# First full version of a hand-synchronised kernel: 16-head attention with rotary and ALiBi, post-layernorm, and a top-2 mixture-of-experts FFN, software-pipelined over 16 batches

A Trainium2 kernel in raw Bass, reviewed for correctness before it was run.

## The reference

~~~python
import numpy as np
import jax
import jax.numpy as jnp
def _softmax(x, axis=-1):
    return jax.nn.softmax(x, axis=axis)
def _gelu(x):
    return jax.nn.gelu(x, approximate=True)
def _silu(x):
    return jax.nn.silu(x)
def _sigmoid(x):
    return jax.nn.sigmoid(x)
def _layernorm(x, axis=-1, eps=1e-05):
    m = jnp.mean(x, axis=axis, keepdims=True)
    v = jnp.var(x, axis=axis, keepdims=True)
    return (x - m) / jnp.sqrt(v + eps)
def _scatter_add(tgt, idx, src, axis=0):
    return tgt.at[idx].add(src)
def _segment_sum(src, seg, n):
    return jax.ops.segment_sum(src, seg, n)
kernel_name = 'mk_seq_postln_d1_jaxref_r4_88f30e'
def setup_inputs(seed: int=0):
    np.random.seed(seed)
    _w = jnp.asarray
    def _L0_attn_setup():
        import jax, jax.numpy as jnp
        import numpy as np
        import math
        DIM = 256
        NUM_HEADS = 16
        HEAD_DIM = DIM // NUM_HEADS
        MAX_BIAS = 8.0
        SCALE = HEAD_DIM ** (-0.5)
        def _alibi_slopes(n):
            def pow2(n):
                start = 2.0 ** (-2.0 ** (-(math.log2(n) - 3)))
                return [start * start ** i for i in range(n)]
            if math.log2(n).is_integer():
                return pow2(n)
            c = 2 ** math.floor(math.log2(n))
            return pow2(c) + _alibi_slopes(2 * c)[0::2][:n - c]
        def _rotate_half(t):
            t1, t2 = jnp.split(t, 2, axis=-1)
            return jnp.concatenate([-t2, t1], axis=-1)
        key = jax.random.key(seed)
        k1, k2, k3, k4 = jax.random.split(key, 4)
        B, N, C = (2, 512, DIM)
        x = jax.random.normal(k1, (B, N, C), dtype=jnp.float32)
        qkv_w = jax.random.normal(k2, (3 * C, C), dtype=jnp.float32) * C ** (-0.5)
        proj_w = jax.random.normal(k3, (C, C), dtype=jnp.float32) * C ** (-0.5)
        proj_b = jax.random.normal(k4, (C,), dtype=jnp.float32) * 0.01
        slopes = jnp.asarray(np.array(_alibi_slopes(NUM_HEADS), dtype=np.float32))
        return {'x': x, 'qkv_w': qkv_w, 'proj_w': proj_w, 'proj_b': proj_b, 'slopes': slopes}
    _L0_attn_in = _L0_attn_setup()
    def _L0_ffn_setup():
        import jax, jax.numpy as jnp
        import numpy as np
        E = 8
        K = 2
        key = jax.random.key(seed)
        ks = jax.random.split(key, 8)
        B, T, d = (4, 512, 256)
        h = 4 * d // E
        s = 0.02
        X = jax.random.normal(ks[0], (B, T, d), jnp.float32)
        routing_W = jax.random.normal(ks[1], (E, d), jnp.float32) * s
        expert_bias = jnp.zeros((E,), jnp.float32)
        sW1 = jax.random.normal(ks[2], (d, h), jnp.float32) * s
        sb1 = jnp.zeros((h,), jnp.float32)
        sW2 = jax.random.normal(ks[3], (h, d), jnp.float32) * s
        sb2 = jnp.zeros((d,), jnp.float32)
        rW1 = jax.random.normal(ks[4], (E, d, h), jnp.float32) * s
        rb1 = jnp.zeros((E, h), jnp.float32)
        rW2 = jax.random.normal(ks[5], (E, h, d), jnp.float32) * s
        rb2 = jnp.zeros((E, d), jnp.float32)
        return dict(X=X, routing_W=routing_W, expert_bias=expert_bias, sW1=sW1, sb1=sb1, sW2=sW2, sb2=sb2, rW1=rW1, rb1=rb1, rW2=rW2, rb2=rb2)
    _L0_ffn_in = _L0_ffn_setup()
    _d = {'L0_attn_x': _L0_attn_in['x'], 'L0_attn_qkv_w': _L0_attn_in['qkv_w'], 'L0_attn_proj_w': _L0_attn_in['proj_w'], 'L0_attn_proj_b': _L0_attn_in['proj_b'], 'L0_attn_slopes': _L0_attn_in['slopes'], 'L0_ffn_routing_W': _L0_ffn_in['routing_W'], 'L0_ffn_expert_bias': _L0_ffn_in['expert_bias'], 'L0_ffn_sW1': _L0_ffn_in['sW1'], 'L0_ffn_sb1': _L0_ffn_in['sb1'], 'L0_ffn_sW2': _L0_ffn_in['sW2'], 'L0_ffn_sb2': _L0_ffn_in['sb2'], 'L0_ffn_rW1': _L0_ffn_in['rW1'], 'L0_ffn_rb1': _L0_ffn_in['rb1'], 'L0_ffn_rW2': _L0_ffn_in['rW2'], 'L0_ffn_rb2': _L0_ffn_in['rb2']}
    _x0 = _d['L0_attn_x']
    _d['L0_attn_x'] = jax.random.normal(jax.random.fold_in(jax.random.key(seed), 1), (16, 512, 256), dtype=_x0.dtype)
    del _x0
    return _d
def reference(L0_attn_x, L0_attn_qkv_w, L0_attn_proj_w, L0_attn_proj_b, L0_attn_slopes, L0_ffn_routing_W, L0_ffn_expert_bias, L0_ffn_sW1, L0_ffn_sb1, L0_ffn_sW2, L0_ffn_sb2, L0_ffn_rW1, L0_ffn_rb1, L0_ffn_rW2, L0_ffn_rb2):
    def _L0_attn_ref(x, qkv_w, proj_w, proj_b, slopes):
        import jax, jax.numpy as jnp
        import numpy as np
        import math
        DIM = 256
        NUM_HEADS = 16
        HEAD_DIM = DIM // NUM_HEADS
        MAX_BIAS = 8.0
        SCALE = HEAD_DIM ** (-0.5)
        def _alibi_slopes(n):
            def pow2(n):
                start = 2.0 ** (-2.0 ** (-(math.log2(n) - 3)))
                return [start * start ** i for i in range(n)]
            if math.log2(n).is_integer():
                return pow2(n)
            c = 2 ** math.floor(math.log2(n))
            return pow2(c) + _alibi_slopes(2 * c)[0::2][:n - c]
        def _rotate_half(t):
            t1, t2 = jnp.split(t, 2, axis=-1)
            return jnp.concatenate([-t2, t1], axis=-1)
        B, N, C = x.shape
        H, D = (NUM_HEADS, HEAD_DIM)
        qkv = (x @ qkv_w.T).reshape(B, N, 3, H, D).transpose(2, 0, 3, 1, 4)
        q, k, v = (qkv[0], qkv[1], qkv[2])
        inv_freq = 1.0 / 10000.0 ** (jnp.arange(0, D, 2, dtype=jnp.float32) / D)
        freqs = jnp.arange(N, dtype=jnp.float32)[:, None] * inv_freq[None, :]
        sin = jnp.tile(jnp.sin(freqs), (1, 2))
        cos = jnp.tile(jnp.cos(freqs), (1, 2))
        q = q * cos + _rotate_half(q) * sin
        k = k * cos + _rotate_half(k) * sin
        attn = jnp.einsum('bhqd,bhkd->bhqk', q, k) * SCALE
        pos = jnp.arange(N, dtype=jnp.float32)
        diff = pos[None, :] - pos[:, None]
        diff = jnp.where(diff > 0, 0.0, diff)
        alibi = diff[None, :, :] * slopes[:, None, None] * MAX_BIAS
        attn = attn + alibi[None]
        w = jax.nn.softmax(attn, axis=-1)
        out = jnp.einsum('bhqk,bhkd->bhqd', w, v)
        out = out.transpose(0, 2, 1, 3).reshape(B, N, C)
        return out @ proj_w.T + proj_b
    def _L0_ffn_ref(X, routing_W, expert_bias, sW1, sb1, sW2, sb2, rW1, rb1, rW2, rb2):
        import jax, jax.numpy as jnp
        import numpy as np
        E = 8
        K = 2
        B, T, d = X.shape
        shared = jax.nn.silu(X @ sW1 + sb1) @ sW2 + sb2
        logits = jnp.einsum('btd,ed->bte', X, routing_W) + expert_bias
        activation = jnp.sqrt(jax.nn.softplus(logits))
        top_vals, top_idx = jax.lax.top_k(activation, K)
        combine = jnp.sum(jax.nn.one_hot(top_idx, E, dtype=X.dtype) * top_vals[..., None], axis=-2)
        Xf = X.reshape(-1, d)
        cf = combine.reshape(-1, E)
        hdn = jax.nn.silu(jnp.einsum('nd,edh->enh', Xf, rW1) + rb1[:, None, :])
        y = jnp.einsum('enh,ehd->end', hdn, rW2) + rb2[:, None, :]
        routed = jnp.einsum('ne,end->nd', cf, y).reshape(B, T, d)
        return shared + routed
    x = L0_attn_x
    x = _layernorm(x + _L0_attn_ref(x, L0_attn_qkv_w, L0_attn_proj_w, L0_attn_proj_b, L0_attn_slopes), axis=-1)
    x = _layernorm(x + _L0_ffn_ref(x, L0_ffn_routing_W, L0_ffn_expert_bias, L0_ffn_sW1, L0_ffn_sb1, L0_ffn_sW2, L0_ffn_sb2, L0_ffn_rW1, L0_ffn_rb1, L0_ffn_rW2, L0_ffn_rb2), axis=-1)
    return x
_drawn_inputs = setup_inputs
def setup_inputs(seed=0):
    import zlib
    import numpy as np
    out = dict(_drawn_inputs(seed))
    spreads = {'L0_ffn_expert_bias': (0.0, 0.1),
     'L0_ffn_sb1': (0.0, 0.732),
     'L0_ffn_sb2': (0.0, 0.1),
     'L0_ffn_rb1': (0.0, 0.501),
     'L0_ffn_rb2': (0.0, 0.1)}
    factors = {'L0_attn_proj_b': 4.119}
    for name, (base, spread) in spreads.items():
        noise = np.random.default_rng([zlib.crc32(name.encode()), seed]).standard_normal(out[name].shape)
        drawn = base * np.exp(spread * noise) if base else spread * noise
        out[name] = jnp.asarray(drawn.astype(out[name].dtype))
    for name, factor in factors.items():
        out[name] = (out[name] * factor).astype(out[name].dtype)
    return out
~~~

## The kernel

A first version; none has passed the check yet.

The kernel runs the whole layer for 16 batches in one raw Bass program, with a small `Queues` helper that records each engine's instructions and turns returned tokens into semaphore waits. Scores are computed twice: once to get row maxima, and once transposed to feed the exponential. Q and K are split into three bf16 parts, and the ALiBi terms and maxima ride in extra contraction rows. A slot plan interleaves the next batch's QKV work and the previous batch's projection, routing and expert jobs between attention tiles, so that TensorE stays busy.

~~~python
from contextlib import ExitStack
import numpy as np
import concourse.bass as bass
from concourse import mybir
ALU = mybir.AluOpType
ACT = mybir.ActivationFunctionType
F32 = mybir.dt.float32
BF16 = mybir.dt.bfloat16
AX = mybir.AxisListType.X
NB, T, C = 16, 512, 256
H, D = 16, 16
E = 8
LAG = 28
PVLAG = 6
NTILE = NB * 64
ROWS = 116
EPS = 1e-5
QPART = (0, 0, 1, 1, 0, 2)
KPART = (0, 1, 0, 1, 2, 0)
class Queues:
    def __init__(self, nc, ctx):
        self.nc, self.ctx = nc, ctx
        self.sems, self.count = {}, {}
        self.todo = {e: [] for e in ("tensor", "vector", "scalar", "gpsimd", "sync")}
    def put(self, engine, fn, waits=(), sem=None, inc=1):
        if sem is not None and sem not in self.sems:
            self.sems[sem] = self.ctx.enter_context(self.nc.semaphore(sem))
            self.count[sem] = 0
        self.todo[engine].append((tuple(w for w in waits if w is not None), fn, sem, inc))
        if sem is None:
            return None
        self.count[sem] += inc
        return (sem, self.count[sem])
    def run(self, engine, eng):
        passed = {}
        for waits, fn, sem, inc in self.todo[engine]:
            for name, value in waits:
                if passed.get(name, 0) < value:
                    eng.wait_ge(self.sems[name], value)
                    passed[name] = value
            if fn is None:
                continue
            ins = fn(eng)
            if sem is not None:
                ins.then_inc(self.sems[sem], inc)
def build(nc, A, out):
    with ExitStack() as ctx:
        _build(nc, ctx, A, out)
def _build(nc, ctx, A, out):
    def sb(name, shape, dt=F32):
        return ctx.enter_context(nc.sbuf_tensor(name, shape, dt))
    def ps(name, shape, dt=F32):
        return ctx.enter_context(nc.psum_tensor(name, shape, dt))
    def dr(name, shape, dt):
        return nc.dram_tensor(name, shape, dt, kind="Internal").ap()
    q = Queues(nc, ctx)
    def pe(fn, *w, s=None):
        return q.put("tensor", fn, w, s)
    def dve(fn, *w, s=None):
        return q.put("vector", fn, w, s)
    def act(fn, *w, s=None):
        return q.put("scalar", fn, w, s)
    def pool(fn, *w, s=None):
        return q.put("gpsimd", fn, w, s)
    def dma(dst, src, *w, s, by="sync"):
        return q.put(by, lambda e: e.dma_start(dst, src), w, s, 16)
    qa = [sb(f"qa{i}", [128, 8, T], BF16) for i in range(3)]
    ka = [sb(f"ka{i}", [128, 8, T], BF16) for i in range(3)]
    ee = sb("ee", [128, 3, 4, T])
    vv = [sb(f"vv{i}", [128, 4, H, 32]) for i in range(2)]
    xT = sb("xT", [128, 2, T])
    wqkv = sb("wqkv", [128, 2, 768])
    wp = sb("wp", [128, 4, C])
    w1 = sb("w1", [128, 9, 2, 128])
    w2 = sb("w2", [128, 9, C])
    rw = sb("rw", [128, 2, E])
    b1 = sb("b1", [128, 9])
    hb1 = sb("hb1", [128, 9])
    ebb = sb("ebb", [128, 4, E])
    sb2 = sb("sb2", [128, C])
    rb2 = sb("rb2", [24, C])
    rb2p = sb("rb2p", [24, 3, C], BF16)
    rope = sb("rope", [128, 2, T])
    raw = sb("raw", [128, T])
    sh = sb("sh", [128, T])
    parts = [sb(f"parts{i}", [128, 3, T], BF16) for i in range(2)]
    idf = sb("idf", [128, 128])
    idb = sb("idb", [128, 128], BF16)
    tri = sb("tri", [128, 2, 128], BF16)
    mA = sb("mA", [128, 3, H, 128], BF16)
    mB = sb("mB", [128, 2, H, 128], BF16)
    sl = sb("sl", [128, H])
    slp = sb("slp", [128, 3, H])
    slq = sb("slq", [128, 3, H], BF16)
    negm = sb("negm", [128, 8, 4])
    mp = sb("mp", [128, 8, 2, 4], BF16)
    mrow = sb("mrow", [8, 4, 128], BF16)
    pvs = sb("pvs", [128, 4, T])
    rb = sb("rb", [128, 4, T])
    sc = sb("sc", [128, 64])
    scr = sb("scr", [128, 64])
    z = sb("z", [128, 4, C])
    x1 = sb("x1", [128, 4, C])
    x1T = sb("x1T", [128, 2, T])
    st = sb("st", [128, 2, 4, 6])
    mv = sb("mv", [128, 2, 4, 2])
    ve = sb("ve", [128, 2, 4])
    rs = sb("rs", [128, 2, 4])
    half = sb("half", [128, 2, 32])
    rr = sb("rr", [128, 12, 4, E])
    rm = sb("rm", [128, 4, 4])
    wkey = sb("wkey", [128, 4, E])
    cp = sb("cp", [128, 4, 3, E], BF16)
    cT = sb("cT", [24, T], BF16)
    sel = sb("sel", [24, E, 128], BF16)
    th = sb("th", [128, T])
    cf = sb("cf", [128, T])
    hs = [sb(f"hs{i}", [128, T]) for i in range(2)]
    pS = [ps(f"pS{i}", [128, T]) for i in range(2)]
    pT = [ps(f"pT{i}", [128, T]) for i in range(2)]
    pV = ps("pV", [128, T])
    pG = ps("pG", [128, T])
    pD = [ps(f"pD{i}", [128, 2, C]) for i in range(2)]
    pGb = pG[:, :].bitcast(BF16)
    d_part = [dr(f"d_part{i}", [2, 3, H, D, T], BF16) for i in range(2)]
    d_bias = dr("d_bias", [2, 3, 3, H, T], BF16)
    d_m = dr("d_m", [NB * H, 2, T], BF16)
    d_sum = [dr(f"d_sum{i}", [4, 4, T], F32) for i in range(2)]
    d_rec = [dr(f"d_rec{i}", [4, 4, T], F32) for i in range(2)]
    l_qkv = dma(wqkv[:, :, :], A["qkv_wT"].rearrange("(c p) n -> p c n", p=128), s="l_qkv")
    def load_xT(b, *w):
        return dma(xT[:, :, :], A["xT"].rearrange("(c p) n -> p c n", p=128)[:, :, b * T:(b + 1) * T], *w, s="l_xT")
    def load_x(b, *w):
        return dma(z[:, :, :], A["x"][b].rearrange("(t p) c -> p t c", p=128), *w, s="l_x")
    xT_in = load_xT(0)
    dma(rope[:, 0, :], A["k_cos"], s="l_rope")
    l_rope = dma(rope[:, 1, :], A["k_sin"], s="l_rope")
    dma(sl[:, :], A["slopes"].rearrange("(a h) -> a h", a=1).broadcast_to([128, H]), s="l_sl", by="scalar")
    l_sl = dma(tri[:, :, :], A["k_tri"], s="l_sl", by="scalar")
    pos = ee[:, 0, 0, 0:384]
    slc = sb("slc", [128, 1])
    dma(pos, A["k_pos"], s="l_pos", by="scalar")
    s_ap = A["slopes"].rearrange("(h a) -> h a", a=1)
    l_pos = None
    for h in range(H):
        l_pos = dma(slc[8 * h:8 * h + 8, :], s_ap[h:h + 1, :].broadcast_to([8, 1]), s="l_pos", by="scalar")
    l_ind = None
    for i in range(3):
        for h in range(8):
            dma(qa[i][96:105, h, :], A["k_qind"], s="l_ind", by="scalar")
            l_ind = dma(ka[i][105:116, h, :], A["k_kind"], s="l_ind", by="scalar")
    l_id = None
    for t_, n_ in ((idb[:, :], "k_idb"), (idf[:, :], "k_idf")):
        l_id = dma(t_, A[n_], s="l_id")
    x_in = load_x(0)
    dma(wp[:, :, :], A["wp"], s="l_w")
    dma(w1[:, :, :, :], A["w1"], s="l_w")
    dma(w2[:, :, :], A["w2"], s="l_w")
    dma(rw[:, :, :], A["rwT"].rearrange("(c p) e -> p c e", p=128), s="l_w")
    dma(b1[:, :], A["b1"], s="l_w")
    dma(sb2[:, :], A["sb2"].rearrange("(a c) -> a c", a=1).broadcast_to([128, C]), s="l_w")
    for t in range(4):
        dma(ebb[:, t, :], A["eb"].rearrange("(a c) -> a c", a=1).broadcast_to([128, E]), s="l_w")
    for p in range(3):
        dma(rb2[8 * p:8 * p + 8, :], A["rb2"], s="l_w")
    dma(sel[:, :, :], A["k_sel"], s="l_w")
    l_w = dma(wkey[:, :, :], A["k_key"], s="l_w")
    def link(fn, *w):
        return dve(fn, *w, s="s_link")
    ones = [dve(lambda e, i=i: e.memset(vv[i][:, :, :, 16:32], 1.0), s="s_set") for i in range(2)][-1]
    k = link(lambda e: e.tensor_scalar(slp[:, 0, :], sl[:, :], -32.0, None, ALU.mult), l_sl)
    k = link(lambda e: e.tensor_copy(slq[:, 0, :], slp[:, 0, :]), k)
    k = link(lambda e: e.tensor_tensor(slp[:, 1, :], slp[:, 0, :], slq[:, 0, :], ALU.subtract), k)
    k = link(lambda e: e.tensor_copy(slq[:, 1, :], slp[:, 1, :]), k)
    k = link(lambda e: e.tensor_tensor(slq[:, 2, :], slp[:, 1, :], slq[:, 1, :], ALU.subtract), k)
    def spread(dst, m, p):
        v = tri[:, m, :].rearrange("p (a j) -> p a j", a=1).broadcast_to([128, H, 128])
        c = slq[:, p, :].rearrange("p (h a) -> p h a", a=1).broadcast_to([128, H, 128])
        return dve(lambda e: e.tensor_tensor(dst, v, c, ALU.mult), k, s="s_set")
    for p in range(3):
        spread(mA[:, p, :, :], 1, p)
    for p in range(2):
        spread(mB[:, p, :, :], 0, p)
    pv_ = ee[:, 1, 0, 0:384]
    pb = parts[0]
    g0 = link(lambda e: e.tensor_scalar(pv_, pos, slc[:, 0:1], 32.0, ALU.mult, ALU.mult), l_pos)
    g1 = link(lambda e: e.tensor_copy(pb[:, 0, 0:384], pv_), g0)
    g2 = link(lambda e: e.tensor_tensor(pv_, pv_, pb[:, 0, 0:384], ALU.subtract), g1)
    g3 = link(lambda e: e.tensor_copy(pb[:, 1, 0:384], pv_), g2)
    g4 = link(lambda e: e.tensor_tensor(pb[:, 2, 0:384], pv_, pb[:, 1, 0:384], ALU.subtract), g3)
    b_w = None
    for p in range(3):
        for side in range(2):
            for r in range(3):
                b_w = dma(d_bias[side, r, p].rearrange("h (c e) -> (h c) e", c=8),
                          pb[:, p, (side * 3 + r) * 64:(side * 3 + r + 1) * 64], g4, s="b_w")
    l_bias = None
    def bias_rows(k_, *w):
        hs_ = slice((k_ % 2) * 8, (k_ % 2) * 8 + 8)
        dma(ka[k_ % 3][96:105, :, :], d_bias[0].rearrange("r p h t -> (r p) h t")[:, hs_, :], b_w, *w,
            s=f"qk_in{k_ % 3}")
        return dma(qa[k_ % 3][105:114, :, :], d_bias[1].rearrange("r p h t -> (r p) h t")[:, hs_, :], b_w, *w,
                   s=f"qk_in{k_ % 3}")
    dve(lambda e: e.memset(half[:, 0, :], -0.5), s="s_set")
    s_half = dve(lambda e: e.memset(half[:, 1, :], 0.5), s="s_set")
    k = link(lambda e: e.tensor_scalar(hb1[:, :], b1[:, :], 0.5, None, ALU.mult), l_w)
    k = link(lambda e: e.tensor_scalar(rb2[:, :], rb2[:, :], 2.0, None, ALU.mult), k)
    k = link(lambda e: e.tensor_copy(rb2p[:, 0, :], rb2[:, :]), k)
    k = link(lambda e: e.tensor_tensor(rb2[:, :], rb2[:, :], rb2p[:, 0, :], ALU.subtract), k)
    k = link(lambda e: e.tensor_copy(rb2p[:, 1, :], rb2[:, :]), k)
    k = link(lambda e: e.tensor_tensor(rb2p[:, 2, :], rb2[:, :], rb2p[:, 1, :], ALU.subtract), k)
    s_const = dve(lambda e: e.tensor_copy(rm[:, 0, :], half[:, 0, 0:4]), k, s="s_set")
    g_free = [None]
    last = {"raw": None, "sh": None, "parts": [b_w, None], "n": 0}
    v_ready = {}
    st_done = {}
    x1_state = {}
    SWAP = [(i // 16) * 16 + (i % 16 + 8) % 16 for i in range(32)]
    def qk_tile(b, half_, side):
        col = side * 256 + half_ * 128
        for c in range(2):
            t = pe(lambda e, c=c: e.matmul(pG[:, :], wqkv[:, c, col:col + 128], xT[:, c, :], start=(c == 0),
                                           stop=(c == 1)),
                   l_qkv, xT_in_of[b], g_free[0], s="s_g" if c else None)
        i = last["n"] % 2
        last["n"] += 1
        unit = 2 * b + half_
        r = act(lambda e: e.copy(raw[:, :], pG[:, :]), t, last["raw"], s="s_raw")
        g_free[0] = r
        s_ = dve(lambda e: e.stream_shuffle(sh[:, :], raw[:, :], SWAP), r, last["sh"], s="s_sh")
        P = parts[i]
        a = pool(lambda e: e.tensor_tensor(raw[:, :], raw[:, :], rope[:, 0, :], ALU.mult), s_, l_rope, s="s_rope")
        a = pool(lambda e: e.tensor_tensor(sh[:, :], sh[:, :], rope[:, 1, :], ALU.mult), s_, s="s_rope")
        a = pool(lambda e: e.tensor_tensor(raw[:, :], raw[:, :], sh[:, :], ALU.add), a, s="s_rope")
        last["sh"] = a
        a = pool(lambda e: e.tensor_scalar(P[:, 0, :], raw[:, :], 1.0, None, ALU.mult), a, last["parts"][i],
                 s="s_rope")
        a = pool(lambda e: e.tensor_tensor(raw[:, :], raw[:, :], P[:, 0, :], ALU.subtract), a, s="s_rope")
        a = pool(lambda e: e.tensor_scalar(P[:, 1, :], raw[:, :], 1.0, None, ALU.mult), a, s="s_rope")
        a = pool(lambda e: e.tensor_tensor(P[:, 2, :], raw[:, :], P[:, 1, :], ALU.subtract), a, s="s_rope")
        last["raw"] = a
        hs_ = slice(half_ * 8, half_ * 8 + 8)
        w = None
        for p in range(3):
            w = dma(d_part[b % 2][side, p, hs_].rearrange("h d t -> (h d) t"), P[:, p, :], a, qk_in.get(unit - 4),
                    s=f"p_w{i}")
        last["parts"][i] = w
        dst = (qa, ka)[side][unit % 3]
        if side == 0:
            bias_rows(unit, st_done.get(unit - 3))
        for n, p in enumerate((QPART, KPART)[side]):
            qk_in[unit] = dma(dst[16 * n:16 * n + 16, :, :], d_part[b % 2][side, p, hs_].rearrange("h d t -> d h t"),
                              w, st_done.get(unit - 3), s=f"qk_in{unit % 3}")
    def v_tiles(b, j):
        for t in range(2):
            for c in range(2):
                tk = pe(lambda e, c=c, t=t: e.matmul(pG[:, t * C:(t + 1) * C],
                                                     xT[:, c, (2 * j + t) * 128:(2 * j + t + 1) * 128],
                                                     wqkv[:, c, 512:768], start=(c == 0), stop=(c == 1)),
                        xT_in_of[b], g_free[0], s="s_g" if (t and c) else None)
        r = act(lambda e: e.copy(vv[b % 2][:, 2 * j:2 * j + 2, :, 0:16],
                                 pG[:, :].rearrange("p (k h d) -> p k h d", k=2, h=H)),
                tk, pv_done.get(4 * (b - 2) + 3), ones, s="s_v")
        g_free[0] = r
        v_ready[b] = r
        return tk
    xT_in_of = {0: xT_in}
    qk_in = {}
    pv_done = {}
    xr_in = {0: x_in}
    def qkv_job(b, n):
        if n < 4:
            qk_tile(b, n // 2, n % 2)
        else:
            tk = v_tiles(b, n - 4)
            if n == 5 and b + 1 < NB:
                xT_in_of[b + 1] = load_xT(b + 1, tk)
    s_max, s_exp, s_ev = {}, {}, {}
    m_in = {}
    m_head = {}
    def s_tile(s):
        b, h, t = s // 64, (s // 4) % 16, s % 4
        unit, hu = s // 32, h % 8
        bank = pS[s % 2]
        qs = slice(t * 128, t * 128 + 128)
        pe(lambda e: e.matmul(bank[:, :], qa[unit % 3][0:114, hu, qs], ka[unit % 3][0:114, hu, :], start=True, stop=False),
           qk_in[unit], l_ind, s_max.get(s - 2))
        for p in range(2):
            tk = pe(lambda e, p=p: e.matmul(bank[:, qs], tri[:, 1, :], mB[:, p, h, :], start=False, stop=(p == 1)),
                    s_const, s="s_s" if p else None)
        n = s // 4
        s_max[s] = dve(lambda e: e.tensor_reduce(negm[:, n % 8, t:t + 1], bank[:, :], AX, ALU.max, negate=True), tk,
                       m_head.get(n - 8), s="s_max")
        if t == 3:
            a = dve(lambda e: e.tensor_copy(mp[:, n % 8, 0, :], negm[:, n % 8, :]), s_max[s], m_head.get(n - 8),
                    s="s_mp")
            m_split[n] = dve(lambda e: e.tensor_tensor(mp[:, n % 8, 1, :], negm[:, n % 8, :], mp[:, n % 8, 0, :],
                                                       ALU.subtract), a, s="s_mp")
    m_split = {}
    m_put = {}
    def m_rows(n):
        b, h = n // 16, n % 16
        tk = pe(lambda e: e.transpose(pGb[0:8, 0:128], mp[:, n % 8, :, :].rearrange("p a t -> p (a t)"), idb[:, :]),
                m_split[n], g_free[0], l_id, s="s_g")
        m_head[n] = tk
        r = act(lambda e: e.copy(mrow[:, n % 4, :], pGb[0:8, 0:128]), tk, m_put.get(n - 4), s="s_mrow")
        g_free[0] = r
        w = dma(d_m[n].rearrange("p (t q) -> (p t) q", t=4), mrow[:, n % 4, :], r, s=f"m_w{n % 4}")
        m_put[n] = w
        m_in[n] = dma(qa[n // 8 % 3][114:116, h % 8, :], d_m[n], w, st_done.get(n // 8 - 3), s=f"m_in{n % 8}")
    def st_tile(u):
        g, kt, hh = u // 16, (u % 16) // 4, u % 4
        b, h = g // 4, (g % 4) * 4 + hh
        unit, hu = u // 32, h % 8
        bank = pT[u % 2]
        ks = slice(kt * 128, kt * 128 + 128)
        pe(lambda e: e.matmul(bank[:, :], ka[unit % 3][0:ROWS, hu, ks], qa[unit % 3][0:ROWS, hu, :], start=True, stop=False),
           m_in[g * 4 + hh], s_exp.get(u - 2))
        for p in range(3):
            tk = pe(lambda e, p=p: e.matmul(bank[:, ks], tri[:, 0, :], mA[:, p, h, :], start=False, stop=(p == 2)),
                    s="s_t" if p == 2 else None)
        if u % 32 == 31:
            st_done[unit] = tk
        w = u // 4
        s_exp[u] = act(lambda e: e.activation(ee[:, w % 3, hh, :], bank[:, :], ACT.Exp, scale=0.25), tk,
                       pv_quad.get(w - 3), g4, s="s_exp")
    pv_quad = {}
    rec_done = {}
    att_done = {}
    def pv_step(w):
        g, kt = w // 4, w % 4
        b = g // 4
        for hh in range(4):
            h = (g % 4) * 4 + hh
            tk = pe(lambda e, hh=hh, h=h: e.matmul(pV[32 * hh:32 * hh + 32, :], vv[b % 2][:, kt, h, :],
                                                   ee[:, w % 3, hh, :], start=(kt == 0), stop=(kt == 3)),
                    s_exp[4 * w + 3], v_ready[b], s_ev.get(g - 1), s="s_pv" if hh == 3 else None)
        pv_quad[w] = tk
        if kt == 3:
            pv_done[g] = tk
            s_ev[g] = act(lambda e: e.copy(pvs[:, g % 4, :], pV[:, :]), tk, proj_done.get(b - 1), s="s_ev")
            if g % 4 == 3:
                normalise(b)
    proj_done = {}
    def normalise(b):
        a = dma(d_sum[b % 2].rearrange("k g t -> k g t"), pvs[16:128:32, :, :], s_ev[4 * b + 3], s="sum_w")
        a = dma(sc[:, :], d_sum[b % 2].rearrange("k g (c e) -> (k g c) e", e=64), a, s="sum_in")
        sums[b] = a
    sums = {}
    def reciprocals(b):
        a = dve(lambda e: e.reciprocal(scr[:, :], sc[:, :]), sums[b], s="s_rec")
        a = dma(d_rec[b % 2].rearrange("k g (c e) -> (k g c) e", e=64), scr[:, :], a, s="rec_w")
        for hh in range(4):
            rec_done[b] = dma(rb[32 * hh:32 * hh + 32, :, :],
                              d_rec[b % 2][hh:hh + 1].broadcast_to([32, 4, T]), a, att_done.get(b - 1), s="rec_in")
    def scale_att(b, g):
        att_done[b] = dve(lambda e: e.tensor_tensor(pvs[:, g, :], pvs[:, g, :], rb[:, g, :], ALU.mult), rec_done[b],
                          s="s_att")
    z_in = {}
    out_w = {}
    def proj_job(b, j):
        for t in range(2):
            for g in range(4):
                tk = pe(lambda e, t=t, g=g: e.matmul(pG[:, t * C:(t + 1) * C],
                                                     pvs[:, g, (2 * j + t) * 128:(2 * j + t + 1) * 128],
                                                     wp[:, g, :], start=(g == 0), stop=(g == 3)),
                        att_done[b], l_w, g_free[0], s="s_g" if (t and g == 3) else None)
        proj_done[b] = tk
        zz = z[:, 2 * j:2 * j + 2, :].rearrange("p t c -> p (t c)")
        z_in[b, j] = dve(lambda e: e.tensor_tensor(zz, pG[:, :], zz, ALU.add), tk, xr_in[b], s="s_z")
        g_free[0] = z_in[b, j]
        for t in (2 * j, 2 * j + 1):
            stats[b, 0, t] = dve(lambda e, t=t: e.bn_stats(st[:, 0, t, :], z[:, t, :]), z_in[b, j], s="s_st")
    stats = {}
    def rstd(b, k):
        a = None
        for t in range(4):
            a = dve(lambda e, t=t: e.bn_aggr(mv[:, k, t, :], st[:, k, t, :]), stats[b, k, t], s="s_st")
        a = link(lambda e: e.tensor_scalar(ve[:, k, :], mv[:, k, :, 1], EPS, None, ALU.add), a)
        return pool(lambda e: e.tensor_tensor(rs[:, k, :], ve[:, k, :], half[:, 0, 0:4], ALU.pow), a, s_half,
                    s="s_pow")
    def norm1(b):
        a = rstd(b, 0)
        for t in range(4):
            n = dve(lambda e, t=t: e.tensor_scalar(x1[:, t, :], z[:, t, :], mv[:, 0, t, 0:1], rs[:, 0, t:t + 1],
                                                   ALU.subtract, ALU.mult), a, x1_state.get(b - 1), s="s_x1")
        x1_in[b] = n
    x1_in, x1T_in, ffn_read = {}, {}, {}
    def turn_job(b, c):
        for t in range(4):
            tk = pe(lambda e, t=t: e.transpose(pG[:, t * 128:t * 128 + 128], x1[:, t, c * 128:c * 128 + 128],
                                               idf[:, :]), x1_in[b], g_free[0], s="s_g" if t == 3 else None)
        r = act(lambda e: e.copy(x1T[:, c, :], pG[:, :]), tk, ffn_read.get(b - 1), s="s_x1T")
        g_free[0] = r
        x1T_in[b] = r
        if c == 1:
            for t in range(4):
                r = pool(lambda e, t=t: e.tensor_tensor(x1[:, t, :], x1[:, t, :], sb2[:, :], ALU.add), tk, l_w,
                         s="s_x1b")
            x1b[b] = r
    x1b = {}
    def route_job(b):
        for t in range(4):
            for c in range(2):
                tk = pe(lambda e, t=t, c=c: e.matmul(pG[:, 8 * t:8 * t + 8], x1T[:, c, t * 128:t * 128 + 128],
                                                     rw[:, c, :], start=(c == 0), stop=(c == 1)),
                        x1T_in[b], g_free[0], s="s_g" if (t == 3 and c) else None)
        a = link(lambda e: e.tensor_tensor(R(0), pG[:, 0:32].rearrange("p (t e) -> p t e", t=4), ebb[:, :, :],
                                           ALU.add), tk, cp_read.get(b - 1))
        g_free[0] = a
        a = link(lambda e: e.tensor_scalar(R(1), R(0), -1.0, None, ALU.mult), a)
        a = link(lambda e: e.tensor_tensor(R(2), R(0), R(1), ALU.min), a)
        a = act(lambda e: e.activation(R(3), R(2), ACT.Exp), a, s="s_u")
        route_u[b] = a
    def R(i):
        return rr[:, i, :, :]
    def RB(i):
        return rm[:, i, :].rearrange("p (t a) -> p t a", a=1).broadcast_to([128, 4, E])
    route_u, cp_read, route_a, route_c = {}, {}, {}, {}
    def route_softplus(b):
        a = link(lambda e: e.tensor_scalar(R(1), R(3), 2.0, None, ALU.add), route_u[b])
        a = link(lambda e: e.reciprocal(R(2), R(1)), a)
        a = link(lambda e: e.tensor_tensor(R(4), R(3), R(2), ALU.mult), a)
        a = link(lambda e: e.tensor_tensor(R(5), R(4), R(4), ALU.mult), a)
        a = link(lambda e: e.tensor_scalar(R(6), R(5), 1.0 / 17, None, ALU.mult), a)
        for n in (15, 13, 11, 9, 7, 5, 3):
            a = link(lambda e, n=n: e.scalar_tensor_tensor(R(6), R(6), 1.0 / n, R(5), ALU.add, ALU.mult), a)
        a = link(lambda e: e.scalar_tensor_tensor(R(6), R(6), 1.0, R(4), ALU.add, ALU.mult), a)
        a = link(lambda e: e.tensor_scalar(R(1), R(0), 0.0, None, ALU.max), a)
        a = link(lambda e: e.scalar_tensor_tensor(R(6), R(6), 2.0, R(1), ALU.mult, ALU.add), a)
        route_a[b] = pool(lambda e: e.tensor_tensor(R(7).rearrange("p t e -> p (t e)"),
                                                    R(6).rearrange("p t e -> p (t e)"), half[:, 1, :], ALU.pow), a,
                          s="s_pow")
    def route_top2(b):
        a = route_a[b]
        src = 7
        for n in range(2):
            a = link(lambda e, src=src: e.tensor_reduce(rm[:, 0, :], R(src), AX, ALU.max), a)
            a = link(lambda e, src=src: e.tensor_tensor(R(1), R(src), RB(0), ALU.is_equal), a)
            a = link(lambda e: e.tensor_tensor(R(2), R(1), wkey[:, :, :], ALU.mult), a)
            a = link(lambda e: e.tensor_reduce(rm[:, 1, :], R(2), AX, ALU.max), a)
            a = link(lambda e, n=n: e.tensor_tensor(R(8 + n), R(2), RB(1), ALU.is_equal), a)
            if n == 0:
                a = link(lambda e: e.scalar_tensor_tensor(R(11), R(8), -1e30, R(7), ALU.mult, ALU.add), a)
                src = 11
        a = link(lambda e: e.tensor_tensor(R(10), R(8), R(9), ALU.add), a)
        a = link(lambda e: e.scalar_tensor_tensor(R(10), R(10), 0.5, R(7), ALU.mult, ALU.mult), a)
        a = link(lambda e: e.tensor_copy(cp[:, :, 0, :], R(10)), a)
        a = link(lambda e: e.tensor_tensor(R(10), R(10), cp[:, :, 0, :], ALU.subtract), a)
        a = link(lambda e: e.tensor_copy(cp[:, :, 1, :], R(10)), a)
        route_c[b] = link(lambda e: e.tensor_tensor(cp[:, :, 2, :], R(10), cp[:, :, 1, :], ALU.subtract), a)
    cT_in = {}
    def cT_job(b):
        for t in range(4):
            tk = pe(lambda e, t=t: e.transpose(pGb[0:24, t * 128:t * 128 + 128],
                                               cp[:, t, :, :].rearrange("p a e -> p (a e)"), idb[:, :]),
                    route_c[b], g_free[0], s="s_g" if t == 3 else None)
        cp_read[b] = tk
        r = act(lambda e: e.copy(cT[:, :], pGb[0:24, 0:T]), tk, ffn_read.get(b - 1), s="s_cT")
        g_free[0] = r
        cT_in[b] = r
    cf_in, hs_in, down = {}, {}, {}
    a_done = {}
    def cf_job(b, e_):
        n = 9 * b + e_
        tk = pe(lambda e: e.matmul(pG[:, :], sel[:, e_ - 1, :], cT[:, :], start=True, stop=True), cT_in[b],
                g_free[0], s="s_g")
        r = act(lambda e: e.copy(cf[:, :], pG[:, :]), tk, a_done.get(n - 1), s="s_cf")
        g_free[0] = r
        cf_in[n] = r
    def up_job(b, e_):
        n = 9 * b + e_
        for c in range(2):
            tk = pe(lambda e, c=c: e.matmul(pG[:, :], w1[:, e_, c, :], x1T[:, c, :], start=(c == 0), stop=(c == 1)),
                    x1T_in[b], l_w, g_free[0], s="s_g" if c else None)
        r = act(lambda e: e.activation(th[:, :], pG[:, :], ACT.Tanh, bias=hb1[:, e_:e_ + 1], scale=0.5), tk, s_const,
                hs_in.get(n - 1), s="s_th")
        if e_ == 0:
            a = dve(lambda e: e.tensor_scalar(hs[n % 2][:, :], pG[:, :], b1[:, 0:1], 0.5, ALU.add, ALU.mult), tk, r,
                    down.get(n - 2), s="s_a")
        else:
            a = dve(lambda e: e.scalar_tensor_tensor(hs[n % 2][:, :], pG[:, :], b1[:, e_:e_ + 1], cf[:, :],
                                                     ALU.add, ALU.mult), tk, r, cf_in[n], down.get(n - 2), s="s_a")
        a_done[n] = a
        g_free[0] = a
        hs_in[n] = dve(lambda e: e.scalar_tensor_tensor(hs[n % 2][:, :], th[:, :], 1.0, hs[n % 2][:, :], ALU.add,
                                                              ALU.mult), a, r, s="s_hs")
    z2_in = {}
    def down_job(b, e_):
        n = 9 * b + e_
        for t in range(4):
            tk = pe(lambda e, t=t: e.matmul(pD[t // 2][:, t % 2, :], hs[n % 2][:, t * 128:t * 128 + 128],
                                            w2[:, e_, :], start=(e_ == 0 and t % 2 == 0), stop=False,
                                            skip_group_check=True),
                    hs_in[n], z2_in.get(b - 1), s="s_d" if t == 3 else None)
        down[n] = tk
        if e_ == 8:
            for t in range(4):
                for p in range(3):
                    tk = pe(lambda e, t=t, p=p: e.matmul(pD[t // 2][:, t % 2, :], cT[:, t * 128:t * 128 + 128],
                                                         rb2p[:, p, :], start=False, stop=(p == 2),
                                                         skip_group_check=True),
                            s_const, s="s_d" if (t == 3 and p == 2) else None)
            ffn_read[b] = tk
            for j in range(2):
                zz = z[:, 2 * j:2 * j + 2, :].rearrange("p t c -> p (t c)")
                xx = x1[:, 2 * j:2 * j + 2, :].rearrange("p t c -> p (t c)")
                z2_in[b] = dve(lambda e, j=j, zz=zz, xx=xx: e.tensor_tensor(
                    zz, pD[j][:, :, :].rearrange("p t c -> p (t c)"), xx, ALU.add), tk, x1b[b], s="s_z2")
                for t in (2 * j, 2 * j + 1):
                    stats[b, 1, t] = dve(lambda e, t=t: e.bn_stats(st[:, 1, t, :], z[:, t, :]), z2_in[b], s="s_st")
            x1_state[b] = z2_in[b]
    def finish(b):
        a = rstd(b, 1)
        for t in range(4):
            n = dve(lambda e, t=t: e.tensor_scalar(z[:, t, :], z[:, t, :], mv[:, 1, t, 0:1], rs[:, 1, t:t + 1],
                                                   ALU.subtract, ALU.mult), a, s="s_o")
        out_w[b] = dma(out[b].rearrange("(t p) c -> p t c", p=128), z[:, :, :], n, s="out_w")
        if b + 1 < NB:
            xr_in[b + 1] = load_x(b + 1, out_w[b])
    plan = {}
    def at(slot, fn, *a):
        plan.setdefault(slot, []).append((fn, a))
    taken = set()
    def job(slot, fn, *a):
        while slot in taken or (slot % 4 == 3):
            slot += 1
        taken.add(slot)
        at(slot, fn, *a)
        return slot
    for b in range(NB):
        o = 64 * b
        if b + 1 < NB:
            for n, w in enumerate((24, 28, 32, 38, 44, 46)):
                job(o + w, qkv_job, b + 1, n)
        e0 = o + LAG + 60 + PVLAG
        at(e0 + 4, reciprocals, b)
        for g in range(4):
            at(e0 + 9 + g, scale_att, b, g)
        p = job(e0 + 13, proj_job, b, 0)
        p = job(p + 2, proj_job, b, 1)
        at(p + 1, norm1, b)
        p = job(p + 5, turn_job, b, 0)
        p = job(p + 1, turn_job, b, 1)
        p = job(p + 2, route_job, b)
        at(p + 1, route_softplus, b)
        u = job(p + 1, up_job, b, 0)
        at(u + 4, down_job, b, 0)
        at(p + 8, route_top2, b)
        p = job(p + 11, cT_job, b)
        for e_ in range(1, 9):
            p = job(p + 1, cf_job, b, e_)
            p = job(p + 1, up_job, b, e_)
            at(p + 3, down_job, b, e_)
        at(p + 7, finish, b)
    for n in range(6):
        qkv_job(0, n)
    for s in range(max(plan) + 1):
        if s < NTILE:
            s_tile(s)
        if 0 <= s - LAG < NTILE:
            st_tile(s - LAG)
        if s >= 7 and s % 4 == 3 and (s - 7) // 4 < NB * H:
            m_rows((s - 7) // 4)
        v = s - LAG - PVLAG
        if v >= 0 and v % 4 == 0 and v // 4 < NTILE // 4:
            pv_step(v // 4)
        for fn, a in plan.get(s, ()):
            fn(*a)
    q.put("sync", None, (out_w[NB - 1],))
    block = ctx.enter_context(nc.Block())
    @block.sync
    def _(e):
        q.run("sync", e)
    @block.tensor
    def _(e):
        q.run("tensor", e)
    @block.vector
    def _(e):
        q.run("vector", e)
    @block.scalar
    def _(e):
        q.run("scalar", e)
    @block.gpsimd
    def _(e):
        q.run("gpsimd", e)
def tables():
    bf = mybir.dt.np(BF16)
    f = np.float32
    t = {}
    inv = (f(1.0) / (f(10000.0) ** (np.arange(0, D, 2, dtype=f) / f(D)))).astype(f)
    fr = (np.arange(T, dtype=f)[:, None] * inv[None, :]).astype(f)
    row = np.arange(128) % D
    t["k_cos"] = np.ascontiguousarray(np.cos(fr).astype(f)[:, row % 8].T)
    sign = np.where(row < 8, f(-1), f(1))[:, None]
    t["k_sin"] = np.ascontiguousarray(np.sin(fr).astype(f)[:, row % 8].T * sign)
    j = np.arange(128)
    t["k_tri"] = np.stack([(j[None, :] <= j[:, None]), (j[:, None] < j[None, :])], 1).astype(bf)
    x = np.arange(T)
    kv = np.stack([(x - 128 * (r + 1)) * (x // 128 == r) for r in range(3)])
    qv = np.stack([-(x - 128 * (r + 1)) * (x // 128 > r) for r in range(3)])
    pos = np.stack([kv, qv]).reshape(6, 8, 64).transpose(1, 0, 2).reshape(8, 384)
    t["k_pos"] = np.tile(pos, (16, 1)).astype(f)
    t["k_qind"] = np.repeat(np.stack([x // 128 > r for r in range(3)]), 3, 0).astype(bf)
    t["k_kind"] = np.concatenate([np.repeat(np.stack([x // 128 == r for r in range(3)]), 3, 0),
                                  np.ones((2, T), bool)]).astype(bf)
    t["k_idb"] = np.eye(128).astype(bf)
    t["k_idf"] = np.eye(128, dtype=f)
    s = np.zeros((24, E, 128), f)
    for p in range(3):
        for e in range(E):
            s[8 * p + e, e] = 1
    t["k_sel"] = s.astype(bf)
    t["k_key"] = np.broadcast_to((8 - np.arange(E)).astype(f), (128, 4, E)).copy()
    return t
def kernel(**inputs):
    import concourse.bacc as _bacc
    from concourse.bass_utils import run_bass_kernel_spmd as _run
    i = {n: np.asarray(a) for n, a in inputs.items()}
    x = i["L0_attn_x"]
    a = {"x": x, "xT": x.reshape(NB * T, C).T, "qkv_wT": i["L0_attn_qkv_w"].T, "slopes": i["L0_attn_slopes"]}
    wp = np.zeros((4, 4, 32, C), np.float32)
    wp[:, :, 0:16, :] = i["L0_attn_proj_w"].T.reshape(4, 4, 16, C)
    wp[0, 0, 16, :] = i["L0_attn_proj_b"]
    a["wp"] = wp.transpose(1, 2, 0, 3).reshape(128, 4, C)
    w1 = np.concatenate([i["L0_ffn_sW1"][None], i["L0_ffn_rW1"]])
    a["w1"] = w1.reshape(9, 2, 128, 128).transpose(2, 0, 1, 3)
    a["w2"] = np.concatenate([i["L0_ffn_sW2"][None], i["L0_ffn_rW2"]]).transpose(1, 0, 2)
    a["b1"] = np.concatenate([i["L0_ffn_sb1"][None], i["L0_ffn_rb1"]]).T
    a["rwT"] = i["L0_ffn_routing_W"].T
    a["eb"] = i["L0_ffn_expert_bias"]
    a["sb2"] = i["L0_ffn_sb2"]
    a["rb2"] = i["L0_ffn_rb2"]
    a.update(tables())
    nc = _bacc.Bacc("TRN2", target_bir_lowering=False, num_devices=1)
    arrays, aps = {}, {}
    for n, v in a.items():
        v = np.ascontiguousarray(v)
        arrays["in_" + n] = v
        aps[n] = nc.dram_tensor("in_" + n, v.shape, mybir.dt.from_np(v.dtype), kind="ExternalInput").ap()
    out = nc.dram_tensor("out_0", (NB, T, C), F32, kind="ExternalOutput").ap()
    build(nc, aps, out)
    r = _run(nc, [arrays], core_ids=[0])
    return r.results[0]["out_0"]
~~~

## The check

The check is the build for the chip, then a run in the instruction-level simulator with its race detector on. The run must end, and the outputs must be finite and agree with the reference within bounds. The ways it can end:

A. it passes
B. a data race: two accesses to the same memory (SBUF, PSUM or DRAM) that nothing orders, a PSUM bank conflict among them
C. a semaphore race: a wait that different increments can meet, or an increment or clear that is not ordered with a wait and can change what the wait sees
D. deadlock or hang: instructions wait on each other for ever, whether the build finds the cycle, the simulator stops, or the run times out
E. NaN or inf turns up in an output or on the way
F. wrong values: finite, but they differ from the reference by more than the check allows
G. a read of memory that was never written or still holds another tile's data, or an access out of bounds
H. the build refuses the kernel: no space, an operand or instruction that the hardware rules do not allow, or a check of the builder such as low-precision accumulation
I. the chip stops the program with an error

## The review, before the run

**Capacity.** SBUF adds up to about 207,400 bytes per partition, under the roughly 208 KiB the Trainium skill's SBUF page leaves usable. PSUM is `pS`×2, `pT`×2, `pV`, `pG`, `pD`×2, exactly eight banks. About 70 semaphores are used.

**Deadlock.** Tokens name only work recorded earlier, and each engine keeps recording order, so no wait cycle can form. The weakness of that design is `.get(...)`: a producer not yet recorded gives `None`, and `put` drops the wait silently. Every `.get` must therefore be checked against slot numbers.

**`qa`/`ka`, three buffers by `unit % 3`.**
- The last PE reader of a unit is `st_tile` with `u = 32*unit+31`. It is recorded at slot `u + LAG = 32*unit + 59`, where `st_done[unit]` is set.
- The refill for unit U waits on `st_done.get(unit - 3)`.
- QKV jobs of batch b+1 are recorded near slots 64b + (24, 28, 32, 38, ...).
- At b=0, n=2, slot 32, `qk_tile(1, 1, 0)` has unit 3 and needs `st_done[0]`. That appears only at slot 59, so the lookup is `None`. The same holds for n=3 at slot 38.
- The DMAs overwrite `qa[0][0:96]`, `qa[0][105:114]`, `ka[0][96:105]` and then `ka[0][0:96]`. Meanwhile `st_tile(4..31)`, at slots 32–59, still reads `qa[0]` and `ka[0]`.
- The DMA follows only the slot-32 projection, through ACT, DVE, Pool and `p_w`. PE reads recorded after that matmul are unordered with it. The chain lasts several slots, so a real overlap is likely too.
- Unit 4 has the same hole on a smaller scale. Its side 0 is recorded at slot 88, but `st_done[1]` comes at slot 91.

**`pvs`.** `s_ev` waits on `proj_done.get(b - 1)`. For g=4 (b=1) it is recorded at slot 110, before that slot's plan runs. `proj_job(0, 1)` is also at slot 110, so the token seen belongs to `proj_job(0, 0)` at slot 108. ACT's overwrite of `pvs[:, 0, :]` is therefore unordered with the second projection half. This is a second, independent hazard.

**Lookups that do resolve.** `pv_quad.get(w-3)` is set at slot 4w+22 and used at 4w+28. `pv_done` for `vv` is set at 64b+30 and used at 64b+44 or later. `down.get(n-2)`, `m_head.get(n-8)`, `m_put.get(n-4)` and `ffn_read.get(b-1)` are recorded before use. `xr_in[1]` is set at slot 160 and used at 172.

**`pG`.** Every user waits on `g_free[0]` and replaces it. In `up_job` the DVE reader waits on the ACT reader, so the bank is never shared.

**`pS`, `pT`, `pV`, `pD`.** They are guarded by `s_max.get(s-2)`, `s_exp.get(u-2)`, `s_ev.get(g-1)` and `z2_in.get(b-1)`. In `down_job` only t%2==0 starts a bank, which matches the Trainium skill's PSUM rule that a start clears the written-bits of the whole bank.

**DMA semaphores.** Shared ones (`l_w`, `l_ind`, `l_pos`, `b_w`, `rec_in`, `qk_in*`) are waited on at the full group total. A later group's increments follow an earlier wait. `m_in{n%8}` is consumed by PE before the transpose that leads to its next increment.

**`sc`, `scr`, `rb`.** They are ordered transitively through `s_ev`, `proj_done`, `att_done` and `rec_done`.

**Numerics and initialisation.** The triangular products give q−k on the diagonal block where k is before q, and the indicator rows give k−q on the earlier key blocks (0 on later ones). The factor 32 times scale 0.25 is 8. All 116 rows of `qa`/`ka` are filled, and pad rows of `pvs` hold finite sums against zero weights, except row 16 at g=0, which meets the projection bias.

**Build risk.** The uncertain places are `pvs[16:128:32]` as a DMA source and `ALU.pow` on GpSimd.

The least trustworthy place is `st_done.get(unit - 3)` in `qk_tile`. The overwrite would also corrupt values, but the missing order is what a race detector should report first.

A 2%, B 80%, C 2%, D 1%, E 1%, F 4%, G 1%, H 8%, I 1%.

Forecast: B

## The result

The version failed with a data race.

~~~text
RaceCondition: Single-core race (core 0)
WRITE(ka0) without proper synchronization with prior op READ(ka0) which is PE instruction #152, but this WRITE is only synchronized with PE instructions through #148. The current op is SDMA packets on HWDGE queue of SP (qSPDynamicHW) engines 0,1,2,3,4,5,6,7,8 (#118 on engine 0).
Prior Instruction I-2436 :  PE Matmult wait:S[s_exp]>=4 out=[dt.float32@pT1_set:[[512, 128], [1, 512]]] in=[dt.bfloat16@qa0_set+512:[[4096, 116], [1, 512]], dt.bfloat16@ka0_set+640:[[4096, 116], [1, 128]]] start_tensor_calc=True stop_tensor_calc=False tile_size=(128, 128) tile_position=(0, 0) 
Current Instruction I-200 :  SP DMACopy out=[dt.bfloat16@ka0_set+393216:[[4096, 9], [1, 4096]]] in=[dt.bfloat16@d_bias_set+4096:[[8192, 9], [1, 4096]]] queue=qSPDynamicHW mode=Copy oob_is_err=True cce_op=AluOpType.bypass single_packet=False ant_dge_precooked=True  update:S[qk_in0]+=16
~~~

## The repair

A later version passed the same check. Against the failing version:

~~~diff
--- before.py
+++ after.py
@@ -17,6 +17,9 @@
 EPS = 1e-5
 QPART = (0, 0, 1, 1, 0, 2)
 KPART = (0, 1, 0, 1, 2, 0)
+class Done(dict):
+    def get(self, k):
+        return None if k < 0 else self[k]
 class Queues:
     def __init__(self, nc, ctx):
         self.nc, self.ctx = nc, ctx
@@ -212,9 +215,9 @@
     s_const = dve(lambda e: e.tensor_copy(rm[:, 0, :], half[:, 0, 0:4]), k, s="s_set")
     g_free = [None]
     last = {"raw": None, "sh": None, "parts": [b_w, None], "n": 0}
-    v_ready = {}
-    st_done = {}
-    x1_state = {}
+    v_ready = Done()
+    st_done = Done()
+    x1_state = Done()
     SWAP = [(i // 16) * 16 + (i % 16 + 8) % 16 for i in range(32)]
     def qk_tile(b, half_, side):
         col = side * 256 + half_ * 128
@@ -245,12 +248,17 @@
             w = dma(d_part[b % 2][side, p, hs_].rearrange("h d t -> (h d) t"), P[:, p, :], a, qk_in.get(unit - 4),
                     s=f"p_w{i}")
         last["parts"][i] = w
-        dst = (qa, ka)[side][unit % 3]
-        if side == 0:
-            bias_rows(unit, st_done.get(unit - 3))
-        for n, p in enumerate((QPART, KPART)[side]):
-            qk_in[unit] = dma(dst[16 * n:16 * n + 16, :, :], d_part[b % 2][side, p, hs_].rearrange("h d t -> d h t"),
-                              w, st_done.get(unit - 3), s=f"qk_in{unit % 3}")
+        part_in[unit, side] = w
+    def assemble(unit):
+        free = st_done.get(unit - 3)
+        bias_rows(unit, free)
+        hs_ = slice((unit % 2) * 8, (unit % 2) * 8 + 8)
+        for side in range(2):
+            dst = (qa, ka)[side][unit % 3]
+            for n, p in enumerate((QPART, KPART)[side]):
+                qk_in[unit] = dma(dst[16 * n:16 * n + 16, :, :],
+                                  d_part[unit // 2 % 2][side, p, hs_].rearrange("h d t -> d h t"),
+                                  part_in[unit, side], free, s=f"qk_in{unit % 3}")
     def v_tiles(b, j):
         for t in range(2):
             for c in range(2):
@@ -264,10 +272,10 @@
         g_free[0] = r
         v_ready[b] = r
         return tk
-    xT_in_of = {0: xT_in}
-    qk_in = {}
-    pv_done = {}
-    xr_in = {0: x_in}
+    xT_in_of = Done({0: xT_in})
+    qk_in, part_in = Done(), Done()
+    pv_done = Done()
+    xr_in = Done({0: x_in})
     def qkv_job(b, n):
         if n < 4:
             qk_tile(b, n // 2, n % 2)
@@ -275,9 +283,9 @@
             tk = v_tiles(b, n - 4)
             if n == 5 and b + 1 < NB:
                 xT_in_of[b + 1] = load_xT(b + 1, tk)
-    s_max, s_exp, s_ev = {}, {}, {}
-    m_in = {}
-    m_head = {}
+    s_max, s_exp, s_ev = Done(), Done(), Done()
+    m_in = Done()
+    m_head = Done()
     def s_tile(s):
         b, h, t = s // 64, (s // 4) % 16, s % 4
         unit, hu = s // 32, h % 8
@@ -296,8 +304,8 @@
                     s="s_mp")
             m_split[n] = dve(lambda e: e.tensor_tensor(mp[:, n % 8, 1, :], negm[:, n % 8, :], mp[:, n % 8, 0, :],
                                                        ALU.subtract), a, s="s_mp")
-    m_split = {}
-    m_put = {}
+    m_split = Done()
+    m_put = Done()
     def m_rows(n):
         b, h = n // 16, n % 16
         tk = pe(lambda e: e.transpose(pGb[0:8, 0:128], mp[:, n % 8, :, :].rearrange("p a t -> p (a t)"), idb[:, :]),
@@ -324,9 +332,9 @@
         w = u // 4
         s_exp[u] = act(lambda e: e.activation(ee[:, w % 3, hh, :], bank[:, :], ACT.Exp, scale=0.25), tk,
                        pv_quad.get(w - 3), g4, s="s_exp")
-    pv_quad = {}
-    rec_done = {}
-    att_done = {}
+    pv_quad = Done()
+    rec_done = Done()
+    att_done = Done()
     def pv_step(w):
         g, kt = w // 4, w % 4
         b = g // 4
@@ -341,12 +349,12 @@
             s_ev[g] = act(lambda e: e.copy(pvs[:, g % 4, :], pV[:, :]), tk, proj_done.get(b - 1), s="s_ev")
             if g % 4 == 3:
                 normalise(b)
-    proj_done = {}
+    proj_done = Done()
     def normalise(b):
         a = dma(d_sum[b % 2].rearrange("k g t -> k g t"), pvs[16:128:32, :, :], s_ev[4 * b + 3], s="sum_w")
         a = dma(sc[:, :], d_sum[b % 2].rearrange("k g (c e) -> (k g c) e", e=64), a, s="sum_in")
         sums[b] = a
-    sums = {}
+    sums = Done()
     def reciprocals(b):
         a = dve(lambda e: e.reciprocal(scr[:, :], sc[:, :]), sums[b], s="s_rec")
         a = dma(d_rec[b % 2].rearrange("k g (c e) -> (k g c) e", e=64), scr[:, :], a, s="rec_w")
@@ -356,8 +364,8 @@
     def scale_att(b, g):
         att_done[b] = dve(lambda e: e.tensor_tensor(pvs[:, g, :], pvs[:, g, :], rb[:, g, :], ALU.mult), rec_done[b],
                           s="s_att")
-    z_in = {}
-    out_w = {}
+    z_in = Done()
+    out_w = Done()
     def proj_job(b, j):
         for t in range(2):
             for g in range(4):
@@ -365,13 +373,14 @@
                                                      pvs[:, g, (2 * j + t) * 128:(2 * j + t + 1) * 128],
                                                      wp[:, g, :], start=(g == 0), stop=(g == 3)),
                         att_done[b], l_w, g_free[0], s="s_g" if (t and g == 3) else None)
-        proj_done[b] = tk
+        if j == 1:
+            proj_done[b] = tk
         zz = z[:, 2 * j:2 * j + 2, :].rearrange("p t c -> p (t c)")
         z_in[b, j] = dve(lambda e: e.tensor_tensor(zz, pG[:, :], zz, ALU.add), tk, xr_in[b], s="s_z")
         g_free[0] = z_in[b, j]
         for t in (2 * j, 2 * j + 1):
             stats[b, 0, t] = dve(lambda e, t=t: e.bn_stats(st[:, 0, t, :], z[:, t, :]), z_in[b, j], s="s_st")
-    stats = {}
+    stats = Done()
     def rstd(b, k):
         a = None
         for t in range(4):
@@ -385,7 +394,7 @@
             n = dve(lambda e, t=t: e.tensor_scalar(x1[:, t, :], z[:, t, :], mv[:, 0, t, 0:1], rs[:, 0, t:t + 1],
                                                    ALU.subtract, ALU.mult), a, x1_state.get(b - 1), s="s_x1")
         x1_in[b] = n
-    x1_in, x1T_in, ffn_read = {}, {}, {}
+    x1_in, x1T_in, ffn_read = Done(), Done(), Done()
     def turn_job(b, c):
         for t in range(4):
             tk = pe(lambda e, t=t: e.transpose(pG[:, t * 128:t * 128 + 128], x1[:, t, c * 128:c * 128 + 128],
@@ -398,7 +407,7 @@
                 r = pool(lambda e, t=t: e.tensor_tensor(x1[:, t, :], x1[:, t, :], sb2[:, :], ALU.add), tk, l_w,
                          s="s_x1b")
             x1b[b] = r
-    x1b = {}
+    x1b = Done()
     def route_job(b):
         for t in range(4):
             for c in range(2):
@@ -416,7 +425,7 @@
         return rr[:, i, :, :]
     def RB(i):
         return rm[:, i, :].rearrange("p (t a) -> p t a", a=1).broadcast_to([128, 4, E])
-    route_u, cp_read, route_a, route_c = {}, {}, {}, {}
+    route_u, cp_read, route_a, route_c = Done(), Done(), Done(), Done()
     def route_softplus(b):
         a = link(lambda e: e.tensor_scalar(R(1), R(3), 2.0, None, ALU.add), route_u[b])
         a = link(lambda e: e.reciprocal(R(2), R(1)), a)
@@ -449,7 +458,7 @@
         a = link(lambda e: e.tensor_tensor(R(10), R(10), cp[:, :, 0, :], ALU.subtract), a)
         a = link(lambda e: e.tensor_copy(cp[:, :, 1, :], R(10)), a)
         route_c[b] = link(lambda e: e.tensor_tensor(cp[:, :, 2, :], R(10), cp[:, :, 1, :], ALU.subtract), a)
-    cT_in = {}
+    cT_in = Done()
     def cT_job(b):
         for t in range(4):
             tk = pe(lambda e, t=t: e.transpose(pGb[0:24, t * 128:t * 128 + 128],
@@ -459,8 +468,8 @@
         r = act(lambda e: e.copy(cT[:, :], pGb[0:24, 0:T]), tk, ffn_read.get(b - 1), s="s_cT")
         g_free[0] = r
         cT_in[b] = r
-    cf_in, hs_in, down = {}, {}, {}
-    a_done = {}
+    cf_in, hs_in, down = Done(), Done(), Done()
+    a_done = Done()
     def cf_job(b, e_):
         n = 9 * b + e_
         tk = pe(lambda e: e.matmul(pG[:, :], sel[:, e_ - 1, :], cT[:, :], start=True, stop=True), cT_in[b],
@@ -485,7 +494,7 @@
         g_free[0] = a
         hs_in[n] = dve(lambda e: e.scalar_tensor_tensor(hs[n % 2][:, :], th[:, :], 1.0, hs[n % 2][:, :], ALU.add,
                                                               ALU.mult), a, r, s="s_hs")
-    z2_in = {}
+    z2_in = Done()
     def down_job(b, e_):
         n = 9 * b + e_
         for t in range(4):
@@ -531,13 +540,16 @@
     for b in range(NB):
         o = 64 * b
         if b + 1 < NB:
+            at(o + 42, assemble, 2 * b + 2)
+            at(o + 62, assemble, 2 * b + 3)
+        if b + 1 < NB:
             for n, w in enumerate((24, 28, 32, 38, 44, 46)):
                 job(o + w, qkv_job, b + 1, n)
         e0 = o + LAG + 60 + PVLAG
-        at(e0 + 4, reciprocals, b)
+        at(e0 + 3, reciprocals, b)
         for g in range(4):
-            at(e0 + 9 + g, scale_att, b, g)
-        p = job(e0 + 13, proj_job, b, 0)
+            at(e0 + 7 + g // 2, scale_att, b, g)
+        p = job(e0 + 9, proj_job, b, 0)
         p = job(p + 2, proj_job, b, 1)
         at(p + 1, norm1, b)
         p = job(p + 5, turn_job, b, 0)
@@ -555,6 +567,8 @@
         at(p + 7, finish, b)
     for n in range(6):
         qkv_job(0, n)
+        if n in (1, 3):
+            assemble(n // 2)
     for s in range(max(plan) + 1):
         if s < NTILE:
             s_tile(s)
~~~

## Which parts matter

Each of these was run through the same check:

- the repair without its part at lines 344 to 360 (from `proj_done = {}`) of the failing version: passed the check
- the repair without its part at lines 368 to 401 (from `proj_done[b] = tk`) of the failing version: passed the check
- the repair without its part at lines 419 to 463 (from `route_u, cp_read, route_a, route_c = {}, {}, {}, {}`) of the failing version: passed the check

## Why

The fault is a wait that was looked up before its producer was recorded. In `qk_tile`, the refill of a `qa`/`ka` buffer is guarded by `bias_rows(unit, st_done.get(unit - 3))` and by `st_done.get(unit - 3)` on the data DMAs. The entry `st_done[unit]` is written only when `st_tile` is recorded with `u % 32 == 31`, at slot 32·unit + 31 + 28. A missing key gives `None`, and `put` discards it through `tuple(w for w in waits if w is not None)`.

For batch 0 the plan records `qkv_job(1, 2)` at slot 32. That is `qk_tile(1, 1, 0)`, so the unit is 3 and the buffer index is 0. It needs `st_done[0]`, which appears at slot 59. The bias DMA therefore waits on `b_w` alone. Any knowledge it has of PE comes from sitting on the sync queue behind the `p_w` DMA, which waits on the Pool chain of the slot-32 projection.

The message fits this exactly.
- Destination offset 393216 is 96 rows of 4096, so the write covers `ka[0][96:105]`. Source offset 4096 is heads 8 to 15. That is the `ka` write in `bias_rows` for unit 3.
- The prior read goes to `pT1`, with `ka0` offset 640 (hu = 1, kt = 1) and `wait:S[s_exp]>=4`. That is `st_tile(5)`, recorded at slot 33.
- PE instructions up to the slot-32 projection: 16 for batch 0's QKV, 99 for 33 score tiles, 20 for `st_tile(0..4)`, 7 for `m_rows`, 4 for the projections at slots 24 and 28, and 2 at slot 32. The total is 148, the message's "through #148".
- `s_tile(33)` takes #149 to #151 and reads buffer 1. `st_tile(5)` opens with #152.

By the same arithmetic, every odd unit is refilled without its wait. From unit 4 on, even units lose it on side 0.

The cure is `assemble` together with its placement. `at(o + 42, assemble, 2 * b + 2)` comes after `st_done[2b-1]` at 64b + 27. `at(o + 62, assemble, 2 * b + 3)` comes after `st_done[2b]` at 64b + 59. The first uses come at 64b + 64 and 64b + 96. The DMAs now carry a real wait on the last PE reader, so the hazard is removed and not merely hidden from the check. No run shows the repair without this part.

`Done` is a guard: its `get` raises on a missing non-negative key. By reading, with the new slots a plain dictionary would return the same token for `st_done`. The runs without the conversions at lines 344 to 360 and 419 to 463 passed, so those are not needed.

The repair also touches a second place, which the tool never reported. In the failing version `s_ev[4]` is recorded at slot 110, before that slot's `proj_job(0, 1)`, so `proj_done.get(0)` holds the token of the first half only. The second half's reads of `pvs` are then unordered with the ACT write. In the repair, `reciprocals`, `scale_att` and `proj_job` move earlier, and the two halves land at slots 104 and 106.

The run without lines 368 to 401, which contain `if j == 1:`, passed. With the moved schedule the later token is already in place, so that condition is not needed. It does not follow that the old schedule was safe. Keeping the old projection slots with `assemble` added is not run, so whether the detector would have stopped on `pvs` is not settled. Neither is whether the failing version's values would have come out wrong.

## On a chip

Very likely harm, not run: with no semaphore wait on those reads, the DMA can replace rows of `qa[0]` and `ka[0]` while `st_tile(5..31)` still multiplies them, giving finite but wrong attention with no error raised. This rests on the code and on the Trainium skill's "Trainium Architecture — The Big Picture" page, which says engines run in parallel and synchronise only through semaphores.

## The review in hindsight

The review named the fault, its place and the letter. The deciding step was evaluating the lookup at recording time: "At b=0, n=2, slot 32, `qk_tile(1, 1, 0)` has unit 3 and needs `st_done[0]`. That appears only at slot 59, so the lookup is `None`." It also listed the `ka[0][96:105]` write, the one the tool reported.

Two details were loose. It counted "`st_tile(4..31)`" as exposed, but `st_tile(4)` is recorded before the slot-32 projection on the same in-order PE queue. The first unordered read is `st_tile(5)`, as #148 and #152 confirm. It also said the DMA follows the projection "through ACT, DVE, Pool and p_w". That holds for the `qa` data DMAs, which wait on `w`. The bias DMA waits on `b_w` only, and inherits the rest by sitting behind the `p_w` DMA's wait on the sync queue.

The `pvs` hazard it added holds by reading, and the repair changes that schedule, but no run reported it.

## What to carry to other kernels

Where waits are tokens looked up while a schedule is being recorded, compare for each lookup the slot that records the producer with the slot that does the lookup. A lookup that returns nothing for "not recorded yet" as well as for "not needed" drops the wait without a sign. Make the two cases differ, and record the refill of a rotated buffer after the last reader of its previous contents, and see that it carries a wait on that reader. A token overwritten by several halves of one job needs the same check: which half had been recorded when it was read?
